# A change to a kernel

A Trainium2 kernel in raw Bass. Each change is traced through the code before it is run; then its result is given, and at the end why.

## The inputs

The reference program's inputs, by name, type and shape:

~~~text
x: float32 [4, 512, 512]
ctx_512: float32 [4, 512, 128]
L0_xattn_W_k: float32 [128, 128]
L0_xattn_b_k: float32 [128]
L0_xattn_ln_gamma: float32 [512]
L0_xattn_ln_beta: float32 [512]
L0_ffn_w_gate: float32 [2048, 512]
L0_ffn_w_up: float32 [2048, 512]
L0_ffn_w_down: float32 [512, 2048]
L1_ffn_gate_w: float32 [512, 8]
L1_ffn_w0: float32 [8, 512, 1024]
L1_ffn_w1: float32 [8, 512, 1024]
L1_ffn_wo: float32 [8, 1024, 512]
L1_ffn_decoder_segment_ids: int32 [4, 512]
L1_ffn_decoder_positions: int32 [4, 512]
~~~

## The kernel

This version passes the check below. Parts that the changes do not touch are left out, as marked.

~~~python
import math
from contextlib import ExitStack
import concourse.bass as bass
import numpy as np
from concourse import mybir
F32 = mybir.dt.float32
F32R = mybir.dt.float32r
BF16 = mybir.dt.bfloat16
I32 = mybir.dt.int32
ALU = mybir.AluOpType
ACT = mybir.ActivationFunctionType
AX = mybir.AxisListType
P = 128
BATCH, SEQ, D = 4, 512, 512
TILES = BATCH * SEQ // P
ST = SEQ // P
DC = D // P
CTX = 128
FF = 2048
FC = FF // P
HEADS, KVH, HD = 32, 8, 16
GROUP = HEADS // KVH
EXPERTS, MOE = 8, 1024
# ... lines 24 to 27 left out
EPS_SCORE, EPS_LN, EPS_Q = 1e-6, 1e-5, 1e-5
SCORE_SCALE = D ** -0.5
MAGIC = 1.5 * 2.0 ** 23
HAD_D, HAD_FF = 1.0 / math.sqrt(D), 1.0 / math.sqrt(FF)
# ... lines 32 to 37 left out
        _, per, before = self.loops.pop()
        assert self.n - before == per, (self.n - before, per)
        self.n = before + per * times
    def inc(self, instruction):
        instruction.then_inc(self.sem, 1)
        self.n += 1
    def wait(self):
        value = self.n
        for i, per, _ in self.loops:
            value = value + i * per
        self.eng.wait_ge(self.sem, value)
        if self.carrier is not None:
            self.eng.sem_inc(self.carrier, 1)
    def step(self, instruction):
        self.inc(instruction)
        self.wait()
class Map:
    def __init__(self, nc, start, end):
        self.nc, self.start, self.at, self.end = nc, start, start, end
    def again(self):
        self.at = self.start
    def tile(self, name, shape, dtype=F32):
        size = int(np.prod(shape[1:])) * mybir.dt.size(dtype)
        t = self.nc.alloc_sbuf_tensor_at(name, list(shape), dtype, offset=self.at)
        self.at += (size + 31) // 32 * 32
        assert self.at <= self.end, (name, self.at - self.end)
        return t
def network(nc, x, ctx_512, w_k, b_k, ln_gamma, ln_beta, w_gate, w_up, w_down, gate_w, w0, w1, wo,
            c_ident, c_hadamard, c_before, c_routing, out):
    with ExitStack() as stack:
# ... lines 68 to 71 left out
        X = keep.tile("x_tiles", [P, TILES * D])
        ident = keep.tile("ident", [P, P])
# ... lines 74 to 86 left out
        st6_all = keep.tile("stats6_all", [P, TILES * 6])
        mv_all = keep.tile("mean_var_all", [P, TILES * 2])
        ve_all = keep.tile("var_eps_all", [P, TILES])
        rstd_all = keep.tile("rstd_all", [P, TILES])
        half_neg_all = keep.tile("minus_half_all", [P, TILES])
        big = Map(nc, keep.end, keep.end + 112 * 1024)
        small = Map(nc, big.end, nc.sbuf_usable_end)
# ... lines 94 to 98 left out
        Y = big.tile("inner_t", [P, FC * SEQ])
        Z = big.tile("inner_half_rotated_t", [P, FC * SEQ])
        big.again()
        Y_lo = big.tile("inner_rotated_t_second", [P, FC * SEQ], F32R)
        Z_hi = big.tile("inner_rotated_t_first", [P, FC * SEQ], F32R)
        neg = [small.tile(f"below_threshold{i}", [P, 512], BF16) for i in range(2)]
        tern = [small.tile(f"ternary_rows{i}", [P, 512], BF16) for i in range(2)]
        small.start = small.at
# ... lines 107 to 123 left out
        small.at = keep_small
# ... lines 125 to 129 left out
        small.at = here
# ... lines 131 to 138 left out
        at_gates = small.at - 4 * 4 * SEQ
        z_s = [Map(nc, at_gates, small.at).tile("inner_rotated_rows0", [P, FF]), z_odd]
# ... lines 141 to 146 stand in the diff
                   Map(nc, at_gates, at_gates + 4096).tile("normed_tiles_t_second1", [P, 2 * D], F32R)]
        am = small.tile("abs_max", [P, ST])
        am_c = small.tile("abs_max_clipped", [P, ST])
        am_r = small.tile("abs_max_reciprocal", [P, ST])
        fac = small.tile("quantise_factor", [P, ST])
        tok_scale = small.tile("token_scale", [P, ST])
# ... lines 153 to 160 left out
        small.start = first_small
        small.again()
        dims_at = Map(nc, big.start + 80 * 1024, big.end)
        ctx_c = dims_at.tile("context_tokens_again", [P, TILES * CTX])
        dims = [dims_at.tile(f"dims_of_tokens{i}", [P, SEQ]) for i in range(2)]
# ... lines 166 to 171 stand in the diff
        row8_i = {n: keep.tile(f"experts_{n}_int", [P, EXPERTS], I32) for n in ("count", "tiles", "wait")}
        all_i = {n: keep.tile(f"all_tiles_{n}", [1, 2], I32) for n in ("half", "stored")}
# ... lines 174 to 180 left out
        k_r = [small.tile(f"key_rows{i}", [P, SEQ], F32R) for i in range(4)]
# ... lines 182 to 187 left out
        gw = small.tile("router_weights", [P, DC * 32])
        before = small.tile("strictly_before", [P, P + EXPERTS])
        pick_rows = before[:, P:P + EXPERTS]
        num_e = small.tile("expert_numbers", [P, ST * EXPERTS])
        region0 = small.tile("expert_regions", [P, EXPERTS])
# ... lines 193 to 198 left out
        both = small.tile("chosen_either", [P, ST * EXPERTS])
# ... lines 200 to 210 left out
        at = Map(nc, prob_at, q_at)
        xn_t_last, lg_t_last = at.tile("normed_t_of_last", [P, ST * D]), at.tile("logits_t_of_last", [P, SEQ])
        xr_w0 = Map(nc, big.start, big.start + 20 * 1024)
        at = Map(nc, big.start + 32 * 1024, big.start + 48 * 1024)
# ... lines 215 to 225 left out
        small = Map(nc, first_small + 32 * 1024 + 8 * 1024, small.end)
# ... lines 227 to 231 left out
        small = Map(nc, first_small, small.end)
        BLOCK = DC * MOE
        w_r = Map(nc, first, small.end).tile("expert_weight_parts", [P, (small.start - first) // 4 + 2 * BLOCK], F32R)
        W_IN = [[(big.start - first) // 4, (big.start - first) // 4 + 2 * BLOCK],
# ... lines 236 to 246 left out
        small.at = first_small + 32 * 1024
# ... lines 248 to 259 left out
        psum = stack.enter_context(nc.psum_tensor("psum", [P, 8 * 512], F32))
        bank = [psum[:, 512 * i:512 * i + 512] for i in range(8)]
# ... lines 262 to 278 left out
        b_normed, b_trans, b_trans_sb, b_fw, b_fac = sem("b_normed"), sem("b_trans"), sem("b_trans_sb"), sem("b_fw"), sem("b_fac")
        b_tq, b_q, b_qt, b_qts = sem("b_tq"), sem("b_q"), sem("b_qt"), sem("b_qts")
        b_dg, b_sps, b_sbc = sem("b_dg"), sem("b_sps"), sem("b_sbc")
        b_gp, b_up, b_g, b_sl, b_y, b_rot = sem("b_gp"), sem("b_up"), sem("b_g"), sem("b_sl"), sem("b_y"), sem("b_rot")
        b_lo, b_half, b_zhi, b_zlo, b_zlo0, b_zc = sem("b_lo"), sem("b_half"), sem("b_zhi"), sem("b_zlo"), sem("b_zlo0"), sem("b_zc")
        b_z, b_fac2, b_tq2, b_q2, b_tr, b_q2ts, b_dn, b_x = (sem("b_z"), sem("b_fac2"), sem("b_tq2"), sem("b_q2"),
                                                             sem("b_tr"), sem("b_q2ts"), sem("b_dn"), sem("b_x"))
        ld_ctx2, c_const, c_ones, c_var, c_rstd = sem("ld_ctx2"), sem("c_const"), sem("c_ones"), sem("c_var"), sem("c_rstd")
        c_qn, c_xt, c_xs, c_hl = sem("c_qn"), sem("c_xt"), sem("c_xs"), sem("c_hl")
# ... lines 288 to 297 left out
        ld_d, ld_w, ld_wo = sem("ld_d"), [sem("ld_w_even"), sem("ld_w_odd")], sem("ld_wo")
# ... lines 299 to 317 left out
        def token_tile(buf, st):
            return buf[:].rearrange("p (c n) -> p c n", c=FC)[:, :, st * P:(st + 1) * P]
        HALVES = slice(0, FC // 2), slice(FC // 2, FC)
        PAIRS = FC // 2
# ... lines 322 to 324 left out
            return bank[(0, 1, 4, 5)[st]]
# ... lines 326 to 344 stand in the diff
        for b_, u_ in ROUTED_AT.items():
            routing_jobs[(u_ + 1, 1)] = [("xt", (b_, 0))]
# ... lines 347 to 350 left out
        def routing(u, after):
            for b, first_unit in ROUTED_AT.items():
# ... lines 353 to 359 stand in the diff
                    jobs += [("max", (u_ + 2, 2 * t_)), ("max", (u_ + 2, 2 * t_ + 1))]
                if there(u_) and not there(u_ + 2):
# ... lines 362 to 368 left out
                jobs += routing_jobs.get((u_, t_), [])
        jobs += [("xt", (BATCH - 1, 0)), ("xt", (BATCH - 1, 1)), ("logits", BATCH - 1), ("pick", BATCH - 1), ("rank", BATCH - 1)]
# ... lines 371 to 376 stand in the diff
            return c_nmd[m % 4], 2 * 16 * (m // 4 + 1)
# ... lines 378 to 388 left out
        def sum_over_experts(op, c, out, values):
# ... lines 390 to 392 left out
            src = by_tile(values)
# ... lines 394 to 423 left out
        def _(sp):
# ... lines 425 to 448 left out
            for piece in range(ZEROED):
                size = n if piece else ROWS // P - n * (ZEROED - 1)
# ... lines 451 to 457 stand in the diff
                n = chunk_n[(b, chunk)]
                sp.wait_ge(c_hl, n + 1)
# ... lines 460 to 477 stand in the diff
                    rows = slice(64 * h, 64 * h + 3 * HD)
                    sp.dma_start(k_r[m % 4][rows, :].bitcast(F32), key_d[m].rearrange("r d n -> (r d) n")).then_inc(c_rows[m % 4], 16)
# ... lines 480 to 495 left out
            def keep_batch(b):
# ... lines 497 to 521 stand in the diff
                    sp.wait_ge(*scattered(0))
# ... lines 523 to 558 left out
            sp.wait_ge(stored, TILES * 16)
            sp.wait_ge(e_st[0], 16 * ((MTILES + 1) // 2))
            sp.wait_ge(e_st[1], 16 * (MTILES // 2))
# ... lines 562 to 567 stand in the diff
            def inverse_root(n):
                pool.wait_ge(ln_var, n)
                nc.gpsimd.tensor_tensor(rstd[:], var_eps[:], half_neg[:], ALU.pow).then_inc(ln_rstd, 1)
            def phase_a(b):
                inverse_root(2 * b + 1)
                inverse_root(2 * b + 2)
                for st in range(ST):
# ... lines 575 to 577 left out
                    nc.gpsimd.tensor_tensor(z, z, beta[:], ALU.add).then_inc(a_zg, 1)
            def half_rotated(b, r):
                pool.wait_ge(b_y, b * FC + 2 * r + 2)
                y = [Y[:, chunk_of(r, h) * SEQ:(chunk_of(r, h) + 1) * SEQ] for h in range(2)]
# ... lines 582 to 588 stand in the diff
            def normed_batch(b):
                inverse_root(2 * BATCH + b + 1)
                pool.wait_ge(ln_rstd, 2 * BATCH + b + 1)
                pool.wait_ge(b_q, b * ST)
                for st in range(ST):
                    nc.gpsimd.tensor_scalar(h_n[:, st * D:(st + 1) * D], tiles(X, b * ST + st), mv[:, 2 * st:2 * st + 1],
                                            rstd[:, st:st + 1], ALU.subtract, ALU.mult).then_inc(b_normed, 1)
# ... lines 596 to 625 stand in the diff
                    for chunk in chunk_at.get(u - 1, []):
# ... lines 627 to 666 left out
            def scatter(b, half):
# ... lines 668 to 673 left out
                for st in (2 * half, 2 * half + 1):
                    t = b * ST + st
                    for k in range(2):
# ... lines 677 to 687 stand in the diff
                if n >= 2:
# ... lines 689 to 695 stand in the diff
                    pool.wait_ge(ld_ctx2, 16)
# ... lines 697 to 771 left out
        def _(act):
# ... lines 773 to 826 left out
            def scale_rows_out(b):
                act.wait_ge(b_sps, b + 1)
                nc.scalar.activation(scale_rows[:], bank[3], ACT.Copy).then_inc(b_sbc, 1)
            def silu_pair(b, r):
                for h in range(2):
                    n = b * FC + 2 * r + h
                    act.wait_ge(b_g, n + 1)
                    if n >= 2:
                        act.wait_ge(b_y, n - 1)
# ... lines 836 to 848 stand in the diff
                act.wait_ge(b_fac2, n + 1)
                if n:
                    act.wait_ge(b_q2, n)
                nc.scalar.activation(h_b[:], z_s[st % 2][:], ACT.Identity, bias=magic[:, 0:1],
                                     scale=fac2[:, st:st + 1]).then_inc(b_tq2, 1)
            def inner_transposed(b, st):
                n = b * ST + st
                act.wait_ge(b_tr, n + 1)
                if n:
                    act.wait_ge(b_dn, n)
                nc.scalar.activation(q2_t[:], psum[:, 0:1024].bitcast(BF16), ACT.Copy).then_inc(b_q2ts, 1)
# ... lines 860 to 864 left out
            def phase_b(b):
# ... lines 866 to 876 stand in the diff
                    first_part_of_tokens(b + 1, 1)
                silu_pair(b, PAIRS - 1)
# ... lines 879 to 912 stand in the diff
                n = chunk_n[(b, chunk)]
# ... lines 914 to 920 stand in the diff
                    act.wait_ge(c_at, u - 1)
                nc.scalar.activation(att_t[u % 2][:], bank[7], ACT.Copy).then_inc(c_oe, 1)
            def attention(u):
# ... lines 924 to 977 left out
            def phase_d():
# ... lines 979 to 1022 left out
# ... lines 1023 to 1030 stand in the diff
            act.wait_ge(pool_const, 4)
# ... lines 1032 to 1036 left out
            nc.scalar.activation(had[:], h_b[:], ACT.Copy).then_inc(had_ready, 1)
# ... lines 1038 to 1043 left out
        def _(dve):
# ... lines 1045 to 1111 left out
            def second_part_of_tokens(b, st):
                dve.wait_ge(b_trans_sb, b * ST + st + 1)
                nc.vector.tensor_tensor(h_lo(st), first_bank(st), h_hi[:, st * D:(st + 1) * D], ALU.subtract).then_inc(b_lo, 1)
            def token_scales(b):
                for st in range(ST):
# ... lines 1117 to 1126 stand in the diff
                    last = nc.vector.tensor_scalar(diag[:, st * P:(st + 1) * P], ident[:], tok_scale[:, st:st + 1], None, ALU.mult)
# ... lines 1128 to 1144 left out
            def gated(b, r):
                for h in range(2):
                    n = b * FC + 2 * r + h
                    if b and r == 0 and h == 0:
                        dve.wait_ge(b_z, 4 * b * ST)
                    dve.wait_ge(b_sl, n + 1)
# ... lines 1151 to 1165 stand in the diff
                s, n = slice(st, st + 1), b * ST + st
                for h in range(2):
                    dve.wait_ge(b_zc, 4 * n + 2 * h + 2)
                    c.inc(nc.vector.tensor_reduce(am2_half[:, h:h + 1], z_s[st % 2][:, h * 2 * D:(h + 1) * 2 * D], AX.X, ALU.max,
                                                  apply_absolute_value=True))
                c.wait()
                c.step(nc.vector.tensor_tensor(am2[:, s], am2_half[:, 0:1], am2_half[:, 1:2], ALU.max))
                c.step(nc.vector.tensor_scalar(am2_c[:, s], am2[:, s], inner_scale[b % 2][:, s], EPS_Q, ALU.mult, ALU.max))
                c.inc(nc.vector.tensor_scalar(deq[:, s], am2_c[:, s], w_mean[:, 2:3], 1.0 / 127.0, ALU.mult, ALU.mult))
                c.step(nc.vector.reciprocal(am2_r[:, s], am2_c[:, s]))
                nc.vector.tensor_scalar(fac2[:, s], am2_r[:, s], inner_scale[b % 2][:, s], 127.0, ALU.mult, ALU.mult).then_inc(b_fac2, 1)
            def quantised_inner(b, st):
                n = b * ST + st
                dve.wait_ge(b_tq2, n + 1)
                if n:
                    dve.wait_ge(b_tr, n)
                nc.vector.tensor_scalar(q_b[:], h_b[:], MAGIC, 127.0, ALU.subtract, ALU.min).then_inc(b_q2, 1)
            def tokens_updated(b, st):
                n = b * ST + st
                dve.wait_ge(b_dn, n + 1)
                xt = tiles(X, n)
                c.wait()
                nc.vector.scalar_tensor_tensor(out=xt, in0=bank[2 + st % 2], scalar=deq[:, st:st + 1], in1=xt,
                                               op0=ALU.mult, op1=ALU.add).then_inc(b_x, 1)
            def tokens_statistics(b, st):
                n = b * ST + st
                dve.wait_ge(b_x, n + 1)
                c.inc(nc.vector.bn_stats(st6_all[:, 6 * n:6 * n + 6], tiles(X, n)))
# ... lines 1194 to 1201 left out
                norm_statistics(1)
# ... lines 1203 to 1248 stand in the diff
                tokens_updated(b, 1)
# ... lines 1250 to 1260 stand in the diff
                    if there(m):
# ... lines 1262 to 1408 left out
            def plan_tiles():
# ... lines 1410 to 1421 left out
                c.inc(nc.vector.tensor_scalar(row8_i["wait"][0:1, :], row8["end"][0:1, :], 1.0, None, ALU.add))
# ... lines 1423 to 1427 left out
                c.step(nc.vector.tensor_reduce(by_mt(mt["before"][:], 1), by_mt(tiles_before[:]), AX.X, ALU.add))
                c.step(nc.vector.tensor_tensor(by_mt(mt["before"][:], 1), num[:, :, 0:1], by_mt(mt["before"][:], 1), ALU.subtract))
                c.step(nc.vector.tensor_scalar(mt["region"][:], mt["expert"][:], float(REGION), None, ALU.mult))
                plan5 = plan[:].rearrange("p (t c) -> p t c", c=5)
                c.step(nc.vector.scalar_tensor_tensor(out=plan5[:, :, 3:4], in0=by_mt(mt["before"][:], 1), scalar=float(P),
                                                      in1=by_mt(mt["region"][:], 1), op0=ALU.mult, op1=ALU.add))
                c.step(nc.vector.tensor_scalar(by_mt(mt["half"][:], 1), num[:, :, 0:1], float(P), None, ALU.mult))
# ... lines 1435 to 1439 left out
                c.step(nc.vector.tensor_scalar(mt_i["half"][:], mt_i["expert"][:], 1, None, ALU.logical_shift_right))
                c.step(nc.vector.tensor_copy(mt["half"][:], mt_i["half"][:]))
# ... lines 1442 to 1447 left out
                    c.step(nc.vector.tensor_scalar(all_i["half"][0:1, parity:parity + 1], row8["end"][0:1, EXPERTS - 1:EXPERTS],
                                                   float(1 - parity), None, ALU.add))
                c.step(nc.vector.tensor_scalar(all_i["half"][:], all_i["half"][:], 1, None, ALU.logical_shift_right))
                c.step(nc.vector.tensor_copy(all_f[:], all_i["half"][:]))
# ... lines 1452 to 1468 stand in the diff
                batch_deviation(BATCH - 1)
# ... lines 1470 to 1484 left out
        def _(pe):
# ... lines 1486 to 1535 left out
            def tokens_transposed(b, st):
                pe.wait_ge(b_normed, b * ST + st + 1)
                if b and st >= 2:
                    pe.wait_ge(b_g, b * FC - 1 + st - 2)
                for k in range(DC):
                    last = nc.tensor.transpose(first_bank(st)[:, k * P:(k + 1) * P], h_n[:, st * D + k * P:st * D + (k + 1) * P], ident[:])
                last.then_inc(b_trans, 1)
# ... lines 1543 to 1579 left out
            def inner_rotated(b, st, g):
                n = b * ST + st
                if st == 0:
                    pe.wait_ge(*((b_g, b_y)[g // 2], (b + 1) * FC))
                else:
                    pe.wait_ge(b_zc, 4 * (n - 1) + g + 1)
                if g % 2 == 0:
                    pe.wait_ge(*second_part(b, st, g // 2))
                for k in range(DC):
                    at = (g * DC + k) * SEQ + st * P
                    for part, y in enumerate((Z_hi, Y_lo)):
                        last = nc.tensor.matmul(bank[4 + g], y[:, at:at + P], had[:, k * D:(k + 1) * D],
                                                start=(k + part == 0), stop=(k + part == DC))
                last.then_inc(b_z, 1)
            def inner_quantised_transposed(b, st):
                n = b * ST + st
# ... lines 1596 to 1601 stand in the diff
            def down_projected(b, st):
                n = b * ST + st
                pe.wait_ge(b_q2ts, n + 1)
                if n >= 2:
                    pe.wait_ge(b_x, n - 1)
                if st == 0 and b + 1 < BATCH:
                    pe.wait_ge(b_qts, 2 * (b + 2))
                if st == 1 and b + 1 < BATCH:
                    pe.wait_ge(b_sbc, b + 2)
                for j in range(FC):
                    last = nc.tensor.matmul(bank[2 + st % 2], q2_t[:, j * P:(j + 1) * P], wd_t[:, j * D:(j + 1) * D],
                                            start=(j == 0), stop=(j == FC - 1))
                last.then_inc(b_dn, 1)
# ... lines 1615 to 1625 left out
            def phase_b(b):
                more = b + 1 < BATCH
# ... lines 1628 to 1637 stand in the diff
                        tokens_transposed(b + 1, 1)
# ... lines 1639 to 1672 stand in the diff
                held[place[job]] = (done, value)
            def chunk_transposed(b, chunk):
                n = chunk_n[(b, chunk)]
                job = ("chunk", (b, chunk))
                if chunk == CTX_CHUNK:
# ... lines 1678 to 1688 stand in the diff
                job = ("max", (m, i))
# ... lines 1690 to 1698 left out
            def neg_max_transposed(m):
                job = ("negmax", m)
# ... lines 1701 to 1788 left out
            def pick(b):
                pe.wait_ge(d_lgc, b + 1)
                job = ("pick", b)
# ... lines 1792 to 1796 left out
            def rank(b):
                pe.wait_ge(d_both, b + 1)
                job = ("rank", b)
                take(job, d_rk, b + 1)
                n = ST * EXPERTS
# ... lines 1802 to 1810 stand in the diff
                unread(12)
# ... lines 1812 to 1891 left out
    before = np.concatenate([np.triu(np.ones((P, P), np.float32), 1), pick], 1)
# ... lines 1893 to 1913 left out
~~~

## The check

Each version is built for the chip and then run in the instruction-level simulator with its race detector on. The run must end, and the outputs must be finite and agree with the reference within bounds. A version can fail by a data race, a semaphore race, a deadlock, NaN or inf, wrong values, a read of memory that it has not written, or a refusal by the build. The simulator fills memory that was never written with NaN and refuses most reads of bytes that still belong to an earlier tile.

## Change 1, to the kernel above

~~~diff
--- before.py
+++ after.py
@@ -141,6 +141,7 @@
         at_tokens = small.at
         h_n = small.tile("normed_tokens_of_batch", [P, ST * D])
         h_b1 = Map(nc, at_tokens, small.at).tile("scaled_tokens", [P, ST * D])
+        qn_first = Map(nc, at_tokens, small.at).tile("query_normed_first", [P, ST * D])
         q2_t = Map(nc, first_small, first_small + 4096).tile("inner_quantised_t", [P, FC * P], BF16)
         q_b1 = Map(nc, first_small, first_small + 4096).tile("quantised_tokens_of_batch", [P, ST * D], BF16)
         h_lo_of = [Map(nc, first_small, first_small + 4096).tile("normed_tiles_t_second0", [P, 2 * D], F32R),
@@ -166,6 +167,8 @@
         dims_hi = [dims_at.tile(f"dims_first{i}", [P, SEQ], F32R) for i in range(2)]
         dims_lo = [dims_at.tile(f"dims_second{i}", [P, SEQ], F32R) for i in range(2)]
         qn = dims_at.tile("query_normed", [P, ST * D])
+        at = Map(nc, big.start + 64 * 1024, big.start + 80 * 1024)
+        dims_lo_first = [at.tile(f"dims_second_first{i}", [P, SEQ], F32R) for i in range(2)]
         slot = [keep.tile(f"slot{k}", [P, TILES], I32) for k in range(2)]
         slot_y = [keep.tile(f"slot_of_result{k}", [P, TILES], I32) for k in range(2)]
         row8 = {n: keep.tile(f"experts_{n}", [P, EXPERTS]) for n in ("tiles", "end")}
@@ -326,19 +329,19 @@
         def chunk_of(r, h):
             return 8 * (r // 4) + r % 4 + 4 * h
         def second_part(b, st, h):
-            return (b_zlo0, b + 1) if (st, h) == (0, 0) else (b_zlo, 7 * b + 2 * st + h)
+            return (b_zlo0, 2 * b + h + 1) if st == 0 else (b_zlo, 6 * b + 2 * st + h - 1)
         def static(i):
             return isinstance(i, int)
         UNITS = BATCH * KVH
         CTX_CHUNK = 4
         def there(u):
             return 0 <= u < UNITS
-        chunk_at = {-2: [(0, 1)], -1: [(0, 2)], 1: [(0, 3)]}
+        chunk_at = {}
         for b_ in range(1, BATCH):
             chunk_at[8 * b_ - 6] = [(b_, CTX_CHUNK)]
             for c_ in range(4):
                 chunk_at.setdefault(8 * b_ + 2 * c_ - 5, []).append((b_, c_))
-        chunk_order = [(0, CTX_CHUNK), (0, 0)] + [x_ for u_ in range(-2, UNITS) for x_ in chunk_at.get(u_, [])]
+        chunk_order = [(0, CTX_CHUNK), (0, 0), (0, 1), (0, 2), (0, 3)] + [x_ for u_ in range(-2, UNITS) for x_ in chunk_at.get(u_, [])]
         chunk_n = {x_: i for i, x_ in enumerate(chunk_order)}
         ROUTED_AT = {0: 11, 1: 19, 2: 26}
         routing_jobs = {}
@@ -353,7 +356,7 @@
                 if u == first_unit + after:
                     return b
             return None
-        jobs = [("chunk", (0, CTX_CHUNK)), ("chunk", (0, 0))]
+        jobs = []
         for u_ in range(-2, UNITS + 1):
             for t_ in range(ST):
                 if there(u_ + 2):
@@ -371,6 +374,10 @@
         place = {job: i % 2 for i, job in enumerate(jobs)}
         def ring(job):
             return psum[:, 1024 * place[job]:1024 * place[job] + 1024]
+        def chunk_columns(b, chunk):
+            return bank[{CTX_CHUNK: 0, 0: 1, 1: 2, 2: 3, 3: 1}[chunk]] if b == 0 else ring(("chunk", (b, chunk)))[:, 0:SEQ]
+        def second_dims(n):
+            return (dims_lo_first if n <= CTX_CHUNK else dims_lo)[n % 2]
         def rows_loaded(m):
             return c_rows[m % 4], 4 * 16 * (m // 4 + 1)
         def neg_max_loaded(m):
@@ -451,7 +458,7 @@
                 at = (ROWS // P - n * (ZEROED - 1) + n * (piece - 1) if piece else 0) * P
                 sp.dma_start(sorted_x[at:at + size * P, :].rearrange("(t p) c -> p t c", p=P),
                              zero_rows[:].rearrange("p (t c) -> p t c", t=1).broadcast_to([P, size, WIDE])).then_inc(d_zf, 16)
-            sp.wait_ge(b_x, BATCH * ST)
+            sp.wait_ge(b_up, BATCH * FC)
             sp.dma_start(ctx_c[:].rearrange("p (t c) -> p t c", c=CTX),
                          ctx_512.rearrange("b (t p) c -> p (b t) c", p=P)).then_inc(ld_ctx2, 16)
             def chunk_rows(b, chunk):
@@ -460,18 +467,19 @@
                 for part in range(3):
                     if chunk == CTX_CHUNK:
                         to = key_d[KVH * b:KVH * b + KVH, part]
-                        of = dims_hi[n % 2] if part < 2 else dims_lo[n % 2]
+                        of = dims_hi[n % 2] if part < 2 else second_dims(n)
                     else:
                         u = KVH * b + 2 * chunk
                         to = query_d[u:u + 2, :, :, part].rearrange("u c h d n -> (u c h) d n")
-                        of = dims_lo[n % 2] if part == 1 else dims_hi[n % 2]
+                        of = second_dims(n) if part == 1 else dims_hi[n % 2]
                     sp.dma_start(to, of[:].bitcast(F32)).then_inc(c_wr[n % 2], 16)
             def unit_rows(m):
                 b, j = m // KVH, m % KVH
                 sp.wait_ge(*chunk_written(chunk_n[(b, CTX_CHUNK)]))
                 sp.wait_ge(*chunk_written(chunk_n[(b, j // 2)]))
                 if m < 4:
-                    sp.wait_ge(c_ones, 6)
+                    sp.wait_ge(b_z, 4 * BATCH * ST)
+                    sp.wait_ge(c_ones, 2 if m < 2 else 4)
                 else:
                     sp.wait_ge(c_s, 16 * (m - 3))
                 for h in range(2):
@@ -497,25 +505,24 @@
                 sp.wait_ge(c_x, KVH * (b + 1))
                 sp.dma_start(out[b].rearrange("(t p) c -> p t c", p=P),
                              X[:, b * ST * D:(b + 1) * ST * D].rearrange("p (t c) -> p t c", c=D)).then_inc(x_saved, 16)
-            sp.wait_ge(c_ones, 6)
-            sp.dma_start(gw[:].rearrange("p (k e) -> p k e", k=DC)[:, :, 0:EXPERTS],
-                         gate_w.rearrange("(k p) e -> p k e", p=P)).then_inc(ld_d, 16)
-            sp.dma_start(before[:], c_before).then_inc(ld_d, 16)
-            sp.dma_start(num_e[:], c_routing[0, 0:ST * EXPERTS].partition_broadcast(P)).then_inc(ld_d, 16)
-            sp.dma_start(region0[:], c_routing[0, ST * EXPERTS:(ST + 1) * EXPERTS].partition_broadcast(P)).then_inc(ld_d, 16)
+            def routing_constants():
+                sp.wait_ge(c_ones, 6)
+                sp.dma_start(gw[:].rearrange("p (k e) -> p k e", k=DC)[:, :, 0:EXPERTS],
+                             gate_w.rearrange("(k p) e -> p k e", p=P)).then_inc(ld_d, 16)
+                sp.dma_start(before[:], c_before).then_inc(ld_d, 16)
+                sp.dma_start(num_e[:], c_routing[0, 0:ST * EXPERTS].partition_broadcast(P)).then_inc(ld_d, 16)
+                sp.dma_start(region0[:], c_routing[0, ST * EXPERTS:(ST + 1) * EXPERTS].partition_broadcast(P)).then_inc(ld_d, 16)
+            for chunk in (CTX_CHUNK, 0, 1, 2, 3):
+                chunk_rows(0, chunk)
             for u in range(-3, UNITS):
-                if u == -3:
-                    chunk_rows(0, CTX_CHUNK)
-                    chunk_rows(0, 0)
-                if u == -1:
-                    chunk_rows(0, 1)
+                if u == 2:
+                    routing_constants()
                 if there(u + 3):
                     unit_rows(u + 3)
                 if there(u + 1):
                     neg_max_rows(u + 1)
                 for chunk in chunk_at.get(u - 1, []):
-                    if chunk != (0, 1):
-                        chunk_rows(*chunk)
+                    chunk_rows(*chunk)
                 if 4 <= u < 12:
                     first_expert(u)
                 if u in (25, 26):
@@ -562,6 +569,7 @@
         @block.gpsimd
         def _(pool):
             nc.gpsimd.memset(half_neg[:], -0.5).then_inc(pool_const, 1)
+            nc.gpsimd.memset(half_neg_all[:], -0.5).then_inc(c_const, 1)
             nc.gpsimd.memset(ones[:], 1.0).then_inc(pool_const, 1)
             nc.gpsimd.memset(magic[:], MAGIC).then_inc(pool_const, 1)
             c = Count(pool, pool_step, pool_waited)
@@ -582,7 +590,7 @@
                 for h, op in enumerate((ALU.add, ALU.subtract)):
                     nc.gpsimd.tensor_tensor(Z[:, chunk_of(r, h) * SEQ:(chunk_of(r, h) + 1) * SEQ], y[0], y[1], op).then_inc(b_half, 1)
             def second_part_of(b, st, h):
-                pool.wait_ge(b_zhi, b * (ST + 1) + (h + 1 if st == 0 else 2 + st))
+                pool.wait_ge(b_zhi, 2 * (b * ST + st) + h + 1)
                 half = HALVES[h]
                 nc.gpsimd.tensor_tensor(token_tile(Y_lo, st)[:, half], token_tile(Y, st)[:, half], token_tile(Z_hi, st)[:, half],
                                         ALU.subtract).then_inc(b_zlo, 1)
@@ -596,30 +604,29 @@
             def phase_b(b):
                 if b == 0:
                     normed_batch(1)
-                for r in range(PAIRS):
+                for r in range(PAIRS - 1):
                     half_rotated(b, r)
-                second_part_of(b, 0, 1)
+                if b == BATCH - 1:
+                    dims_split(0, CTX_CHUNK)
+                    dims_split(0, 0)
                 for st in range(1, ST):
                     second_part_of(b, st, 0)
                     second_part_of(b, st, 1)
+                    if b == BATCH - 1:
+                        dims_split(0, st)
                 if b + 2 < BATCH:
                     normed_batch(b + 2)
+                if b + 2 == BATCH:
+                    pool.wait_ge(b_q, BATCH * ST)
+                    normed_queries(0)
             def phase_c(c):
-                nc.gpsimd.memset(half_neg_all[:], -0.5).then_inc(c_const, 1)
-                pool.wait_ge(b_x, BATCH * ST)
-                pool.wait_ge(c_const, 1)
-                pool.wait_ge(c_var, 1)
-                nc.gpsimd.tensor_tensor(rstd_all[:], ve_all[:], half_neg_all[:], ALU.pow).then_inc(c_rstd, 1)
-                pool.wait_ge(c_rstd, 1)
-                normed_queries(0)
+                pool.wait_ge(b_dn, BATCH * ST)
                 for v in v_u:
                     nc.gpsimd.memset(v[:], 0.0).then_inc(c_const, 1)
                 pool.wait_ge(c_const, 1 + 8)
                 for v in v_u:
                     nc.gpsimd.memset(v[:].rearrange("p (t c) -> p t c", c=32)[:, :, HD:HD + 1], 1.0).then_inc(c_const, 1)
                 pool.wait_ge(c_const, 1 + 8 + 8)
-                dims_split(0, CTX_CHUNK)
-                dims_split(0, 0)
                 for u in range(-2, UNITS + 1):
                     if there(u + 2):
                         values(u + 2)
@@ -677,11 +684,17 @@
                         pool.indirect_dma_start(out=sorted_x, out_offset=bass.IndirectOffsetOnAxis(ap=slot[k][:, t:t + 1], axis=0),
                                                 in_=xr[b][k][:, st * WIDE:(st + 1) * WIDE], in_offset=None).then_inc(d_sc[b % 2], 16)
             def normed_queries(b):
-                if b:
+                s = slice(ST * b, ST * b + ST)
+                pool.wait_ge(c_const, 1)
+                pool.wait_ge(c_var, b + 1)
+                nc.gpsimd.tensor_tensor(rstd_all[:, s], ve_all[:, s], half_neg_all[:, s], ALU.pow).then_inc(c_rstd, 1)
+                pool.wait_ge(c_rstd, b + 1)
+                if b > 1:
                     pool.wait_ge(c_xt, chunk_n[(b - 1, 3)] + 1)
+                to = qn if b else qn_first
                 for st in range(ST):
                     i = b * ST + st
-                    nc.gpsimd.tensor_scalar(qn[:, st * D:(st + 1) * D], X[:, i * D:(i + 1) * D], mv_all[:, 2 * i:2 * i + 1],
+                    nc.gpsimd.tensor_scalar(to[:, st * D:(st + 1) * D], X[:, i * D:(i + 1) * D], mv_all[:, 2 * i:2 * i + 1],
                                             rstd_all[:, i:i + 1], ALU.subtract, ALU.mult).then_inc(c_qn, 1)
             def dims_split(b, chunk):
                 n = chunk_n[(b, chunk)]
@@ -689,7 +702,7 @@
                     pool.wait_ge(*chunk_written(n - 2))
                 pool.wait_ge(c_xs, n + 1)
                 c.step(nc.gpsimd.tensor_copy(dims_hi[n % 2][:], dims[n % 2][:]))
-                nc.gpsimd.tensor_tensor(dims_lo[n % 2][:], dims[n % 2][:], dims_hi[n % 2][:], ALU.subtract).then_inc(c_hl, 1)
+                nc.gpsimd.tensor_tensor(second_dims(n)[:], dims[n % 2][:], dims_hi[n % 2][:], ALU.subtract).then_inc(c_hl, 1)
             def values(m):
                 b, j = m // KVH, m % KVH
                 if m == 0:
@@ -836,13 +849,13 @@
                     nc.scalar.activation(g_silu[h][:], g_s[h][:], ACT.Silu, scale=w_mean[:, 0:1]).then_inc(b_sl, 1)
             def first_part(b, st):
                 act.wait_ge(b_rot, 2 * (b * ST + st) + 2)
-                if st == 0:
-                    for half in HALVES:
-                        nc.scalar.activation(token_tile(Z_hi, st)[:, half], token_tile(Y, st)[:, half], ACT.Copy).then_inc(b_zhi, 1)
-                    return
-                nc.scalar.activation(token_tile(Z_hi, st), token_tile(Y, st), ACT.Copy).then_inc(b_zhi, 1)
+                for half in HALVES:
+                    nc.scalar.activation(token_tile(Z_hi, st)[:, half], token_tile(Y, st)[:, half], ACT.Copy).then_inc(b_zhi, 1)
             def rotated_rows(b, st, g):
-                act.wait_ge(b_z, 4 * (b * ST + st) + g + 1)
+                n = b * ST + st
+                act.wait_ge(b_z, 4 * n + g + 1)
+                if n >= 2 and g == 0:
+                    act.wait_ge(b_tq2, n - 1)
                 nc.scalar.activation(z_s[st % 2][:, g * D:(g + 1) * D], bank[4 + g], ACT.Copy).then_inc(b_zc, 1)
             def scaled_inner(b, st):
                 n = b * ST + st
@@ -866,11 +879,14 @@
                 more = b + 1 < BATCH
                 silu_pair(b, 0)
                 if b:
-                    scaled_inner(b - 1, 3)
+                    inner_transposed(b - 1, 2)
                 silu_pair(b, 1)
                 if b:
+                    scaled_inner(b - 1, 3)
+                silu_pair(b, 2)
+                if b:
                     inner_transposed(b - 1, 3)
-                for r in range(2, PAIRS - 1):
+                for r in range(3, PAIRS - 1):
                     silu_pair(b, r)
                 if more:
                     first_part_of_tokens(b + 1, 0)
@@ -879,34 +895,44 @@
                 if more:
                     first_part_of_tokens(b + 1, 2)
                     first_part_of_tokens(b + 1, 3)
+                else:
+                    chunk_out(0, CTX_CHUNK)
+                    chunk_out(0, 0)
                 first_part(b, 0)
                 rotated_rows(b, 0, 0)
                 first_part(b, 1)
-                rotated_rows(b, 0, 1)
-                first_part(b, 2)
-                rotated_rows(b, 0, 2)
-                rotated_rows(b, 0, 3)
+                for g in range(1, 4):
+                    rotated_rows(b, 0, g)
                 if more:
                     scaled_tokens(b + 1)
+                else:
+                    chunk_out(0, 1)
                 rotated_rows(b, 1, 0)
+                first_part(b, 2)
                 scaled_inner(b, 0)
                 for g in range(1, 4):
                     rotated_rows(b, 1, g)
+                rotated_rows(b, 2, 0)
+                if not more:
+                    chunk_out(0, 2)
+                rotated_rows(b, 2, 1)
                 inner_transposed(b, 0)
-                rotated_rows(b, 2, 0)
                 first_part(b, 3)
                 scaled_inner(b, 1)
-                for g in range(1, 4):
-                    rotated_rows(b, 2, g)
+                rotated_rows(b, 2, 2)
+                rotated_rows(b, 2, 3)
+                if not more:
+                    chunk_out(0, 3)
+                rotated_rows(b, 3, 0)
+                inner_transposed(b, 1)
+                rotated_rows(b, 3, 1)
+                scaled_inner(b, 2)
                 if more:
                     scale_rows_out(b + 1)
-                inner_transposed(b, 1)
-                rotated_rows(b, 3, 0)
-                scaled_inner(b, 2)
-                for g in range(1, 4):
-                    rotated_rows(b, 3, g)
-                inner_transposed(b, 2)
+                rotated_rows(b, 3, 2)
+                rotated_rows(b, 3, 3)
                 if not more:
+                    inner_transposed(b, 2)
                     scaled_inner(b, 3)
                     inner_transposed(b, 3)
             def chunk_out(b, chunk):
@@ -914,7 +940,7 @@
                 act.wait_ge(c_xt, n + 1)
                 if n >= 2:
                     act.wait_ge(c_hl, n - 1)
-                nc.scalar.activation(dims[n % 2][:], ring(("chunk", (b, chunk)))[:, 0:SEQ], ACT.Copy).then_inc(c_xs, 1)
+                nc.scalar.activation(dims[n % 2][:], chunk_columns(b, chunk), ACT.Copy).then_inc(c_xs, 1)
             def attended_out(u):
                 act.wait_ge(c_pv, ST * (u + 1))
                 if u >= 2:
@@ -1023,8 +1049,6 @@
                 tile_loop(act, step)
                 store(MTILES - 1, 0)
             def phase_c():
-                chunk_out(0, CTX_CHUNK)
-                chunk_out(0, 0)
                 for u in range(-2, UNITS + 1):
                     attention(u)
             act.wait_ge(ld_const, 5 * 16)
@@ -1117,10 +1141,21 @@
                     dve.wait_ge(b_fw, b * ST + st + 1)
                     c.inc(nc.vector.tensor_reduce(am[:, st:st + 1], bank[st], AX.X, ALU.max, apply_absolute_value=True))
                 c.wait()
-                c.step(nc.vector.tensor_scalar(am_c[:], am[:], HAD_D, EPS_Q, ALU.mult, ALU.max))
-                c.inc(nc.vector.tensor_scalar(tok_scale[:], am_c[:], 1.0 / 127.0, None, ALU.mult))
-                c.step(nc.vector.reciprocal(am_r[:], am_c[:]))
-                nc.vector.tensor_scalar(fac[:], am_r[:], 127.0 * HAD_D, None, ALU.mult).then_inc(b_fac, 1)
+                for st in range(ST):
+                    s = slice(st, st + 1)
+                    c.inc(nc.vector.tensor_scalar(am_c[:, s], am[:, s], HAD_D, EPS_Q, ALU.mult, ALU.max))
+                c.wait()
+                for st in range(ST):
+                    s = slice(st, st + 1)
+                    c.inc(nc.vector.reciprocal(am_r[:, s], am_c[:, s]))
+                c.wait()
+                for st in range(ST):
+                    s = slice(st, st + 1)
+                    last = nc.vector.tensor_scalar(fac[:, s], am_r[:, s], 127.0 * HAD_D, None, ALU.mult)
+                last.then_inc(b_fac, 1)
+                for st in range(ST):
+                    s = slice(st, st + 1)
+                    c.inc(nc.vector.tensor_scalar(tok_scale[:, s], am_c[:, s], 1.0 / 127.0, None, ALU.mult))
             def scale_diagonals(b):
                 c.wait()
                 for st in range(ST):
@@ -1151,15 +1186,20 @@
                     dve.wait_ge(b_up, n + 1)
                     nc.vector.tensor_tensor(Y[:, chunk_of(r, h) * SEQ:(chunk_of(r, h) + 1) * SEQ], bank[6 + h], g_silu[h][:],
                                             ALU.mult).then_inc(b_y, 1)
+            def half_rotated(b, r):
+                dve.wait_ge(b_y, b * FC + 2 * r + 2)
+                y = [Y[:, chunk_of(r, h) * SEQ:(chunk_of(r, h) + 1) * SEQ] for h in range(2)]
+                for h, op in enumerate((ALU.add, ALU.subtract)):
+                    nc.vector.tensor_tensor(Z[:, chunk_of(r, h) * SEQ:(chunk_of(r, h) + 1) * SEQ], y[0], y[1], op).then_inc(b_half, 1)
             def second_stage(b, st):
                 if st == 0:
                     dve.wait_ge(b_half, (b + 1) * FC)
                 x0, x1 = token_tile(Z, st)[:, 0:8], token_tile(Z, st)[:, 8:16]
                 nc.vector.tensor_tensor(token_tile(Y, st)[:, 0:8], x0, x1, ALU.add).then_inc(b_rot, 1)
                 nc.vector.tensor_tensor(token_tile(Y, st)[:, 8:16], x0, x1, ALU.subtract).then_inc(b_rot, 1)
-            def second_part_of_inner(b):
-                dve.wait_ge(b_zhi, b * (ST + 1) + 1)
-                half = HALVES[0]
+            def second_part_of_first(b, h):
+                dve.wait_ge(b_zhi, 2 * b * ST + h + 1)
+                half = HALVES[h]
                 nc.vector.tensor_tensor(token_tile(Y_lo, 0)[:, half], token_tile(Y, 0)[:, half], token_tile(Z_hi, 0)[:, half],
                                         ALU.subtract).then_inc(b_zlo0, 1)
             def inner_scales(b, st):
@@ -1203,46 +1243,53 @@
             def phase_b(b):
                 more = b + 1 < BATCH
                 for r in range(PAIRS):
+                    if b and r == 4:
+                        tokens_updated(b - 1, 3)
                     gates_scaled(b, r)
-                    if b and r == 0:
-                        inner_scales(b - 1, 3)
                     if more and r == PAIRS - 1:
                         second_part_of_tokens(b + 1, 0)
                         second_part_of_tokens(b + 1, 1)
                     gated(b, r)
                     if b and r == 0:
-                        tokens_updated(b - 1, 2)
+                        inner_scales(b - 1, 3)
                     if b and r == 1:
                         quantised_inner(b - 1, 3)
+                        tokens_updated(b - 1, 2)
+                    if b and r == 2:
                         tokens_statistics(b - 1, 2)
-                    if b and r == 2:
-                        tokens_updated(b - 1, 3)
-                    if b and r == 3:
+                    if b and r == 4:
                         tokens_statistics(b - 1, 3)
+                    if b and r == 5:
+                        queries_deviation(b - 1)
+                half_rotated(b, PAIRS - 1)
                 if more:
                     second_part_of_tokens(b + 1, 2)
+                second_stage(b, 0)
+                if more:
                     second_part_of_tokens(b + 1, 3)
-                second_stage(b, 0)
-                second_part_of_inner(b)
+                second_part_of_first(b, 0)
+                second_part_of_first(b, 1)
                 second_stage(b, 1)
-                second_stage(b, 2)
                 if more:
                     token_scales(b + 1)
+                else:
+                    for k in k_r[0:2]:
+                        nc.vector.memset(k[:].bitcast(F32), 1.0).then_inc(c_ones, 1)
                 inner_scales(b, 0)
+                second_stage(b, 2)
                 if more:
                     quantised_tokens(b + 1)
                 quantised_inner(b, 0)
                 if more:
                     scale_diagonals(b + 1)
-                second_stage(b, 3)
-                if more:
                     quantised_tokens_t(b + 1)
                 inner_scales(b, 1)
+                second_stage(b, 3)
                 quantised_inner(b, 1)
-                tokens_updated(b, 0)
                 if b + 2 < BATCH:
                     dve.wait_ge(b_normed, ST * (b + 2))
                     norm_statistics(b + 2)
+                tokens_updated(b, 0)
                 tokens_statistics(b, 0)
                 inner_scales(b, 2)
                 quantised_inner(b, 2)
@@ -1250,11 +1297,19 @@
                 tokens_statistics(b, 1)
                 if not more:
                     inner_scales(b, 3)
+                    for k in k_r[2:4]:
+                        nc.vector.memset(k[:].bitcast(F32), 1.0).then_inc(c_ones, 1)
+                    quantised_inner(b, 3)
                     tokens_updated(b, 2)
-                    quantised_inner(b, 3)
                     tokens_statistics(b, 2)
                     tokens_updated(b, 3)
-                    tokens_statistics(b, 3)
+            def queries_deviation(b):
+                c.wait()
+                for t in range(b * ST, b * ST + ST):
+                    c.inc(nc.vector.bn_aggr(mv_all[:, 2 * t:2 * t + 2], st6_all[:, 6 * t:6 * t + 6]))
+                c.wait()
+                nc.vector.tensor_scalar(ve_all[:, b * ST:(b + 1) * ST], mv_all[:, 2 * b * ST + 1:2 * (b + 1) * ST:2], 1.0, EPS_LN,
+                                        ALU.mult, ALU.add).then_inc(c_var, 1)
             def attention(u):
                 m = u + 2
                 for t in range(ST):
@@ -1452,17 +1507,15 @@
                 c.step(nc.vector.tensor_scalar(all_i["stored"][:], all_f[:], 16.0, None, ALU.mult))
                 nc.vector.tensor_scalar(plan5[:, :, 2:3], by_mt(mt["expert"][:], 1), 2.0, 1.0, ALU.mult, ALU.add).then_inc(d_plan, 1)
             def phase_c():
-                c.wait()
-                for t in range(TILES):
-                    c.inc(nc.vector.bn_aggr(mv_all[:, 2 * t:2 * t + 2], st6_all[:, 6 * t:6 * t + 6]))
-                c.wait()
-                nc.vector.tensor_scalar(ve_all[:], mv_all[:, 1:2 * TILES:2], 1.0, EPS_LN, ALU.mult, ALU.add).then_inc(c_var, 1)
-                for k in k_r:
-                    nc.vector.memset(k[:].bitcast(F32), 1.0).then_inc(c_ones, 1)
+                dve.wait_ge(c_xt, CTX_CHUNK + 1)
                 nc.vector.memset(nm_parts[:].bitcast(F32), 0.0).then_inc(c_ones, 1)
                 nc.vector.memset(gw[:], 0.0).then_inc(c_ones, 1)
+                for u in (-2, -1):
+                    attention(u)
+                tokens_statistics(BATCH - 1, 3)
+                queries_deviation(BATCH - 1)
                 dve.wait_ge(c_ones, 6)
-                for u in range(-2, UNITS + 1):
+                for u in range(UNITS + 1):
                     attention(u)
                 for t in range(TILES - ST, TILES):
                     last_statistics(t)
@@ -1596,6 +1649,8 @@
                 pe.wait_ge(b_q2, n + 1)
                 if n:
                     pe.wait_ge(b_q2ts, n)
+                if st == 0 and b + 1 == BATCH:
+                    pe.wait_ge(c_xs, CTX_CHUNK + 1)
                 for j in range(FC):
                     last = nc.tensor.transpose(bank_b[j // 8][:, (j % 8) * P:(j % 8 + 1) * P], q_b[:, j * P:(j + 1) * P], ident_b[:])
                 last.then_inc(b_tr, 1)
@@ -1628,10 +1683,12 @@
                 for r in range(PAIRS):
                     gate_and_up(b, r)
                     if b and r == 0:
+                        inner_quantised_transposed(b - 1, 2)
+                    if b and r == 1:
                         down_projected(b - 1, 2)
-                    if b and r == 1:
+                    if b and r == 2:
                         inner_quantised_transposed(b - 1, 3)
-                    if b and r == 2:
+                    if b and r == 3:
                         down_projected(b - 1, 3)
                     if more and r == PAIRS - 2:
                         tokens_transposed(b + 1, 0)
@@ -1639,34 +1696,41 @@
                 if more:
                     tokens_rotated(b + 1, 0)
                     tokens_transposed(b + 1, 2)
+                    tokens_transposed(b + 1, 3)
                     tokens_rotated(b + 1, 1)
-                    tokens_transposed(b + 1, 3)
                     tokens_rotated(b + 1, 2)
                     tokens_rotated(b + 1, 3)
+                else:
+                    for chunk in (0, 1, 2, CTX_CHUNK):
+                        chunk_transposed(0, chunk)
                 for g in range(4):
                     inner_rotated(b, 0, g)
+                if not more:
+                    chunk_transposed(0, 3)
                 for g in range(4):
                     inner_rotated(b, 1, g)
                 if more:
                     tokens_quantised_transposed(b + 1)
+                inner_rotated(b, 2, 0)
+                inner_rotated(b, 2, 1)
                 inner_quantised_transposed(b, 0)
-                inner_rotated(b, 2, 0)
+                inner_rotated(b, 2, 2)
                 down_projected(b, 0)
+                inner_rotated(b, 2, 3)
+                inner_rotated(b, 3, 0)
+                inner_quantised_transposed(b, 1)
+                inner_rotated(b, 3, 1)
                 if more:
                     scales_spread(b + 1)
-                for g in range(1, 4):
-                    inner_rotated(b, 2, g)
-                inner_quantised_transposed(b, 1)
-                inner_rotated(b, 3, 0)
                 down_projected(b, 1)
-                for g in range(1, 4):
-                    inner_rotated(b, 3, g)
-                inner_quantised_transposed(b, 2)
+                inner_rotated(b, 3, 2)
+                inner_rotated(b, 3, 3)
                 if not more:
+                    inner_quantised_transposed(b, 2)
                     down_projected(b, 2)
                     inner_quantised_transposed(b, 3)
                     down_projected(b, 3)
-            held = [None, None]
+            held = [None, (b_x, BATCH * ST)]
             def take(job, done, value):
                 if held[place[job]] is not None:
                     pe.wait_ge(*held[place[job]])
@@ -1678,11 +1742,17 @@
                     pe.wait_ge(ld_ctx2, 16)
                 else:
                     pe.wait_ge(c_qn, ST * (b + 1))
-                take(job, c_xs, n + 1)
+                if b:
+                    take(job, c_xs, n + 1)
+                elif chunk == 3:
+                    pe.wait_ge(c_xs, 2)
+                elif chunk != CTX_CHUNK:
+                    pe.wait_ge(b_x, (BATCH - 1) * ST)
+                columns = chunk_columns(b, chunk)
                 for t in range(ST):
                     src = (ctx_c[:, (b * ST + t) * CTX:(b * ST + t + 1) * CTX] if chunk == CTX_CHUNK
-                           else qn[:, t * D + chunk * P:t * D + (chunk + 1) * P])
-                    last = nc.tensor.transpose(ring(job)[:, t * P:(t + 1) * P], src, ident[:])
+                           else (qn if b else qn_first)[:, t * D + chunk * P:t * D + (chunk + 1) * P])
+                    last = nc.tensor.transpose(columns[:, t * P:(t + 1) * P], src, ident[:])
                 last.then_inc(c_xt, 1)
             def maximum(m, i, h, first):
                 p, st = i // ST, i % ST
@@ -1802,9 +1872,7 @@
                 nc.tensor.matmul(ring(job)[:, 0:n], before[:, 0:P], both[:], start=True, stop=True)
                 nc.tensor.matmul(ring(job)[:, n:2 * n], ones[:], both[:], start=True, stop=True).then_inc(d_rank, 1)
             def phase_c():
-                pe.wait_ge(c_const, 17)
-                chunk_transposed(0, CTX_CHUNK)
-                chunk_transposed(0, 0)
+                pe.wait_ge(b_zc, 4 * BATCH * ST)
                 for u in range(-2, UNITS + 1):
                     attention(u)
             def phase_d():
~~~

### Trace

Step 1. The diff in order.
- `qn_first`: 8 KiB alias at `at_tokens`, beside `h_n` and `h_b1`. `dims_lo_first`: two 2 KiB F32R tiles in `big` at 64 KiB.
- `second_part`: new values on `b_zlo0` and `b_zlo`. `chunk_at = {}`, `chunk_order` starts CTX, 0, 1, 2, 3, and `jobs = []`.
- `chunk_columns`: for batch 0, CTX bank 0, chunk 0 bank 1, chunk 1 bank 2, chunk 2 bank 3, chunk 3 bank 1. `second_dims` picks `dims_lo_first` for n <= 4.
- SP: the context load waits on `b_up` 64; the first four units wait on `b_z` 64 and `c_ones` 2 or 4; routing constants move to u == 2.
- Pool: `c_const` memset moves first, pair 7 of the half rotation leaves, `dims_split` for batch 0 moves into phase_b, and `rstd_all` is computed per batch.
- ACT: `b_zhi` twice per tile, new `b_tq2` wait, `chunk_out` for batch 0 moves into phase_b(3).
- DVE: token scales by column, `half_rotated(b, 7)`, `second_part_of_first` twice, memsets of `k_r` early, `queries_deviation` per batch.
- PE: inner transposes and down projections reordered, five batch 0 chunks moved into phase_b(3), `held` starts with `(b_x, 16)` for ring 1, phase_c waits `b_zc` 64.

Step 2. Second parts. Pool waits `2 * (b * ST + st) + h + 1` on `b_zhi`. At b=0, st=1, h=0 that is 3, ACT's third half tile. At b=3, st=3, h=1 it is 32, the last. PE for st=1, h=0 wants `b_zlo` 6b+1, and for st=3, h=1 wants 6b+6; Pool makes six per batch. For st=0 it wants `b_zlo0` 2b+h+1, and DVE makes two. The numbers agree.

Step 3. Does splitting the half rotation between Pool and DVE open a gap on `b_half`? Pool makes 14 increments and DVE 2 per batch, and `second_stage` waits `(b + 1) * FC` = 16, 32, 48, 64. Pool's next-batch pair needs later `b_y` values that DVE issues only after this wait, so no early increment can stand in for a missing one.

Step 4. `z_s` reuse. `rotated_rows` for n=2 waits `b_tq2` 1, and `scaled_inner(b, 0)` is ahead of it on ACT. For n=3 the value is 2, with `scaled_inner(b, 1)` ahead. For n=4 it is 3: `scaled_inner(0, 2)` is in the tail of phase_b(0). No cycle, and the old rows are consumed before overwrite.

Step 5. Queries of batch 0. Pool reaches `normed_queries(0)` at the end of phase_b(2), after `b_q` 16. `c_var` 1 comes from `queries_deviation(0)` in DVE phase_b(1), r=5, after `tokens_statistics(0, 3)` at r=4. `half_neg_all` is covered by `c_const` 1. PE needs `c_qn` 4, which Pool gives without anything from phase_b(3). No cycle here.

Step 6. `dims_lo_first` covers bytes 64 to 72 KiB of `big`; Y and Z take 0 to 64 KiB. The tiles placed above 64 KiB by the dense phase are left out, so their lifetime cannot be checked from print.

Step 7. Batch 0 chunks. The numbers come from `chunk_order`: CTX n=0, chunk 0 n=1, chunk 1 n=2, chunk 2 n=3, chunk 3 n=4. ACT in phase_b(3) issues `chunk_out(0, CTX_CHUNK)` first. Its wait is `act.wait_ge(c_xt, n + 1)`, which is `c_xt` >= 1. It then reads `chunk_columns(0, CTX_CHUNK)`, bank 0.

PE in phase_b(3) runs `for chunk in (0, 1, 2, CTX_CHUNK): chunk_transposed(0, chunk)`. Each call ends in `last.then_inc(c_xt, 1)`:
- chunk 0 writes bank 1, `c_xt` = 1;
- chunk 1 writes bank 2, `c_xt` = 2;
- chunk 2 writes bank 3, `c_xt` = 3;
- CTX writes bank 0, `c_xt` = 4.

So `c_xt` 1 says that chunk 0 is in bank 1. It says nothing of bank 0.

Step 8. Does another line order the CTX transposes before ACT's read? Ahead of `chunk_out(0, CTX_CHUNK)` ACT has `silu_pair(3, 7)`, which waits on `b_g` and `b_y`. Those come from gate and up work, before any chunk transpose on PE. `chunk_out` has one other wait, `c_hl`, only for n >= 2. `ld_ctx2` is waited on by PE and not by ACT. Nothing on ACT waits for `c_xt` 4 before this read.

Does a line order them the other way, with PE held until ACT has read? For batch 0 the CTX chunk skips `take`, skips `c_xs` 2 and skips `b_x`; its only wait is `pe.wait_ge(ld_ctx2, 16)`. That comes from SP, after `b_up` 64. PE in phase_b(3) waits on `c_xs` only for chunk 3 and at `inner_quantised_transposed(3, 0)`, both later than the CTX write.

So ACT's read of bank 0 and PE's write of bank 0 are unordered in both directions. ACT can start once chunk 0 is done, while PE still has two chunks and the CTX transposes to issue. The Trainium skill states that a TensorE write and a ScalarE read of one bank and quadrant at once are a PSUM collision. Even without overlap ACT would copy stale columns as the context's keys.

Step 9. The other chunks. n=1 waits `c_xt` 2 for bank 1, written at 1. n=2 waits 3 for bank 2, written at 2. n=3 waits 4 for bank 3, written at 3. n=4 waits 5; chunk 3 reuses bank 1 after PE's `c_xs` 2, which covers ACT's read of chunk 0. Only CTX is ahead of its data.

Step 10. Could a hang come first? PE's chunk 0 wants `b_x` 12, from `tokens_updated(2, 3)` at r=4 of DVE phase_b(3); its `down_projected(2, 3)` is at r=3 on PE. SP's `b_up` 64 needs no chunk. Pool's `dims_split(0, CTX_CHUNK)` wants `c_xs` 1, which ACT gives before `first_part(3, 0)`. `held` for ring 1 wants `b_x` 16, from the DVE phase_b(3) tail. No cycle appears up to the bank 0 read.

Step 11. Ranking. The bank 0 fault rests on printed lines alone and holds on every schedule: the semaphore count of the first transpose is taken for the context chunk, which PE issues fourth. Wrong keys would show only in later outputs, while the detector meets the unordered pair at the access itself. The forecast is a data race on PSUM bank 0 between ACT's `chunk_out(0, CTX_CHUNK)` and PE's `chunk_transposed(0, CTX_CHUNK)`.

Verdict before the run: it fails with a data race (chance of passing: 4 in 100).

### Result

The version failed with a data race.

~~~text
PsumBankConflict: PSUM bank conflict (core 0): PE WRITE(psum) and the earlier Activation READ(psum) both use PSUM bank 0, partitions 0-31, and nothing orders them: the earlier instruction is Activation instruction #299 and engine PE is only synchronized with Activation instructions through #296.
Prior Instruction I-2794 : ACT Activation wait:S[c_xt]>=1 out=[dt.float32@dims_of_tokens0_134_set:[[512, 128], [1, 512]]] in=[dt.float32@psum_set:[[4096, 128], [1, 512]], 0, 1, 0] func=ActivationFunctionType.Copy  update:S[c_xs]++1
Current Instruction I-9869 :  PE Matmult wait:S[ld_ctx2]>=16 out=[dt.float32@psum_set:[[4096, 128], [1, 128]]] in=[dt.float32@ident_50_set:[[128, 128], [1, 128]], dt.float32@context_tokens_again_133_set:[[2048, 128], [1, 128]]] start_tensor_calc=True stop_tensor_calc=True is_transpose=True tile_size=(128, 128) tile_position=(0, 0) 
~~~

## Trying a fix

Steps 7 and 8 found it: Activation #299 passes `c_xt` >= 1 on chunk 0 alone, while PE writes bank 0 fourth. ACT must count four transposes. Step 10 stopped short of a second slip, mended too: `chunk_out(0, 3)` stands behind `inner_transposed(3, 0)`, whose transposes want `c_xs` 5.

~~~diff
--- before.py
+++ after.py
@@ -917,4 +917,6 @@
                     chunk_out(0, 2)
                 rotated_rows(b, 2, 1)
+                if not more:
+                    chunk_out(0, 3)
                 inner_transposed(b, 0)
                 first_part(b, 3)
@@ -922,6 +924,4 @@
                 rotated_rows(b, 2, 2)
                 rotated_rows(b, 2, 3)
-                if not more:
-                    chunk_out(0, 3)
                 rotated_rows(b, 3, 0)
                 inner_transposed(b, 1)
@@ -938,5 +938,5 @@
             def chunk_out(b, chunk):
                 n = chunk_n[(b, chunk)]
-                act.wait_ge(c_xt, n + 1)
+                act.wait_ge(c_xt, max(n + 1, CTX_CHUNK))
                 if n >= 2:
                     act.wait_ge(c_hl, n - 1)
~~~

At `c_xt` 4 banks 0 to 3 are all written, and from n = 3 on the value stays n + 1. The moved `chunk_out(0, 3)` needs `c_xt` 5 and `c_hl` 3, both reachable without `inner_transposed(3, 0)`, so `c_xs` 5 arrives. The main risk is a further fault in the tail: the early `k_r` memsets, `qn_first` and `dims_lo_first` rest on left-out layout. That weighs considerably. Chance of passing: 66 in 100.

The patched version passed the check.

The pass confirms that both edits together suffice in the simulator; the patched version was not run on a chip. This is a cure: ACT now waits for the context's own increment. The higher count on chunks 0 and 1 adds no order behind that wait. ACT's copies can no longer begin while PE is still on the first four chunks. The moved `chunk_out(0, 3)` was not tested alone; the printed waits alone argue for it.

## Why change 1 failed

The deciding rule comes from the code: a counting semaphore names a chunk only if the producer increments in the consumer's numbering, or if the consumer waits for the later increment. Before change 1, PE in `phase_c` transposed `CTX_CHUNK` first and chunk 0 second, in the order of `chunk_order`, which protected ACT's wait for n + 1.

The code also holds a second fault, a deadlock behind the race. An engine that executes in order must not stand at a wait whose increment depends on an instruction that comes later on the same engine. In the failing version ACT at `inner_transposed(3, 0)` waits for `b_tr` 13. PE gives it in `inner_quantised_transposed(3, 0)`, which waits for `c_xs` 5. ACT gives that only in `chunk_out(0, 3)`, further down.

On a chip. ACT could copy stale columns as context keys, and an overlap of TensorE write and ScalarE read in one bank and quadrant is a collision by the Trainium skill's PSUM page. Not run on a chip.

The trace in hindsight. The forecast was right. Steps 7 and 8 decided it.

Step 6 is false where it says "bytes 64 to 72 KiB": two F32R tiles of 512 columns take 2 KiB each, so they cover 64 to 68 KiB of `big`. The same step left open the lifetime of tiles above 64 KiB; the pass of the patched version shows no conflict there.

Step 10 looked for cycles only up to the bank 0 read, and so did not reach the one at `inner_quantised_transposed(3, 0)`. The first run could not show it either, since it stopped at the race. The pass of the patched version does not show what the unmoved `chunk_out(0, 3)` would have done; that rests on the printed waits.

To carry over. When a change reorders the producers behind one counting semaphore, recount which item makes each increment and compare it with the consumer's numbering, here `chunk_order` against PE's issue order. Each consumer's wait, or an earlier wait on the same engine, must cover the increment of the bank it reads. Then follow each new wait, here `c_xs` 5, back to the instruction that feeds it, and check that no engine stands ahead of that instruction on the wait's own result.
